# A change to a kernel

A Trainium2 kernel in Tile. Each change is traced through the code before it is run; then its result is given, and at the end why.

## The inputs

The reference program's inputs, by name, type and shape:

~~~text
x: float32 [32, 256, 256]
ctx_1024: float32 [32, 256, 256]
mask_1x1xSxS2_ik0: int32 [1, 1, 256, 256]
L0_attn_Wqa: float32 [256, 64]
L0_attn_Wqb: float32 [64, 256]
L0_attn_Wkva: float32 [256, 32]
L0_attn_Wkvb: float32 [32, 128]
L0_attn_Wout: float32 [256, 256]
L0_attn_bout: float32 [256]
L0_xattn_wq: float32 [256, 256]
L0_xattn_bq: float32 [256]
L0_xattn_wk: float32 [256, 256]
L0_xattn_bk: float32 [256]
L0_xattn_wv: float32 [256, 256]
L0_xattn_bv: float32 [256]
L0_xattn_wo: float32 [256, 256]
L0_xattn_bo: float32 [256]
L0_ffn_w1: float32 [1024, 256]
L0_ffn_b1: float32 [1024]
L0_ffn_w2: float32 [256, 1024]
L0_ffn_b2: float32 [256]
~~~

## The kernel

This version passes the check below.

~~~python
from contextlib import ExitStack
import numpy as np
import concourse.bass as bass
import concourse.tile as tile
from concourse import mybir
from concourse.masks import make_identity
from concourse._compat import with_exitstack
F32 = mybir.dt.float32
F32R = mybir.dt.float32r
BF16 = mybir.dt.bfloat16
F16 = mybir.dt.float16
F8 = mybir.dt.float8e4
I32 = mybir.dt.int32
AF = mybir.ActivationFunctionType
ALU = mybir.AluOpType
AX = mybir.AxisListType
PSUM = bass.MemoryType.PSUM
B, S, E = 32, 256, 256
H, KVH, D = 16, 4, 16
QL, KVL, FF = 64, 32, 1024
P = 128
G = 4
HB = 32
TOK = 2 * S
NI = B * S // TOK
NT = TOK // P
EC = E // P
FC = FF // P
SCALE = D ** -0.5
NEG_CAUSAL = -1.0e30
NEG_MASK = -float(2 ** 32)
HIGHEST = 3.0e38
NO_CAP = float(2 ** 100)
EPS = 1e-5
@with_exitstack
def decoder_layer(
    ctx: ExitStack,
    tc: tile.TileContext,
    x, ctxT, mask,
    w_a, w_q, w_k, w_v, w_out, b_out,
    x_wq, x_bq, x_wk, x_bk, x_wv, x_bv, x_wo, x_bo,
    f_w1, f_b1, f_w2, f_b2,
    cossin, ones2, low, sel,
    out,
):
    nc = tc.nc
    const = ctx.enter_context(tc.tile_pool(name="const", bufs=1))
    act = ctx.enter_context(tc.tile_pool(name="act", bufs=2))
    sm = ctx.enter_context(tc.tile_pool(name="sm", bufs=2))
    p_sc = ctx.enter_context(tc.tile_pool(name="p_sc", bufs=3, space=PSUM))
    p_mm = ctx.enter_context(tc.tile_pool(name="p_mm", bufs=2, space=PSUM))
    def mm_bank(name):
        return p_mm.tile([P, 512], F32, tag="mm", name=name)
    def two_banks(name):
        return p_sc.tile([P, 2, 512], F32, tag="sc", name=name)
    def fetch(t, src):
        nc.sync.dma_start(out=t, in_=src)
        return t
    def load(name, src):
        return fetch(const.tile(list(src.shape), src.dtype, name=name), src)
    def load_x(i):
        xt = act.tile([P, NT, E], F32, tag="x", name=f"x_{i}", bufs=5)
        return fetch(xt, x[i * TOK : (i + 1) * TOK, :].rearrange("(t p) e -> p t e", p=P))
    def load_ctx(i):
        ct = act.tile([P, EC, TOK], F32, tag="ctxT", name=f"ctxT_{i}", bufs=1)
        return fetch(ct, ctxT[:, i * TOK : (i + 1) * TOK].rearrange("(c p) t -> p c t", p=P))
    half = const.tile([P, NT], F32, name="half")
    nc.vector.memset(half, -0.5)
    ident = const.tile([P, P], F32, name="ident")
    make_identity(nc, ident)
    ident_r = const.tile([P, P], F32R, name="ident_r")
    nc.vector.tensor_copy(ident_r, ident)
    mask_t = act.tile([P, 2, 2, S], F32, tag="x", name="mask_t", bufs=5)
    first = load_x(0)
    wa_sb = load("wa_sb", w_a)
    bout_sb = load("bout_sb", b_out)
    wk_f = fetch(sm.tile([P, 2, E], F32, tag="hl", name="wk_f", bufs=3), w_k)
    wq_f = fetch(sm.tile([P, 2, E], F32, tag="hl", name="wq_f", bufs=3), w_q)
    cs_sb = load("cs_sb", cossin)
    wv_f = fetch(sm.tile([P, KVH * D], F32, tag="ms", name="wv_f"), w_v)
    low_sb = load("low_sb", low)
    ones2_f = fetch(sm.tile([P, P], F32, tag="nmT", name="ones2_f"), ones2)
    sel_f = fetch(act.tile([4 * H, 4, P], F32, tag="oT", name="sel_f"), sel)
    wk_s = const.tile([P, 2, E], F32R, name="wk_s")
    wq_s = [const.tile([P, 2, E], F32R, name=f"wq_{h}") for h in "hl"]
    wv_s = const.tile([P, KVH * D], F32R, name="wv_s")
    ones2_sb = const.tile([P, P], F32R, name="ones2_sb")
    sel_sb = const.tile([4 * H, 4, P], F32R, name="sel_sb")
    causal_qk = const.tile([P, S], BF16, name="causal_qk")
    mb_qk = const.tile([P, 2, S], BF16, name="mb_qk")
    cap_kq = const.tile([P, 2, S], BF16, name="cap_kq")
    keep = const.tile([P, S], BF16, name="keep")
    w2_q = const.tile([P, FC, E], F8, name="w2_q")
    b2_q = const.tile([P, E], F16, name="b2_q")
    def latent_weights():
        nc.scalar.copy(wq_s[0], wq_f)
        nc.gpsimd.tensor_tensor(wq_s[1], wq_f, wq_s[0].bitcast(F32), ALU.subtract)
        for w, f in ((wk_s, wk_f), (wv_s, wv_f)):
            hi = sm.tile(list(f.shape), F32R, tag="t", name="hi_w")
            nc.scalar.copy(hi, f)
            nc.vector.scalar_tensor_tensor(w, hi.bitcast(F32), low_sb, f, ALU.mult, ALU.add)
    def score_constants():
        nc.vector.tensor_copy(ones2_sb, ones2_f)
        nc.gpsimd.tensor_copy(sel_sb, sel_f)
        tri_f = sm.tile([P, S], F32, tag="t", name="tri_f")
        nc.gpsimd.memset(tri_f, 0.0)
        nc.gpsimd.affine_select(
            out=tri_f, in_=tri_f, compare_op=ALU.is_ge, fill=NEG_CAUSAL,
            base=P, pattern=[[-1, S]], channel_multiplier=1,
        )
        nc.vector.tensor_copy(causal_qk, tri_f)
    def striped(name, shape, n, column):
        tiles = []
        for i in range(n):
            t = const.tile(shape, F32, name=f"{name}_{i}")
            nc.gpsimd.memset(t, 0.0)
            if column is not None:
                nc.gpsimd.memset(t[:, :, :, column : column + 1], 1.0)
            tiles.append(t)
        return tiles
    maxima = [t.bitcast(F32R) for t in striped("maxima", [P, 2, 4, HB], 2, None)]
    v_self = striped("v_self", [P, NT, KVH, HB], 1, 1)[0]
    v_cross = striped("v_cross", [P, NT, H, HB], 1, 1)[0]
    mask_sb = mask_t[:, 0].bitcast(I32)
    w2_f = [
        act.tile([P, FC // 2, E], F32, tag=tag, name=f"w2_f{h}", bufs=1)
        for h, tag in enumerate(("hq", "xnF"))
    ]
    b2_f = sm.tile([P, E], F32, tag="y16", name="b2_f", bufs=1)
    later = {}
    for name, src in (
        ("xwk", x_wk), ("xbk", x_bk), ("xwv", x_wv), ("xbv", x_bv), ("wout", w_out),
        ("xwq", x_wq), ("xbq", x_bq), ("xwo", x_wo), ("xbo", x_bo), ("w1", f_w1), ("b1", f_b1),
    ):
        later[name] = (const.tile(list(src.shape), src.dtype, name=f"{name}_sb"), src)
    xwk_sb, xbk_sb, xwv_sb, xbv_sb, wout_sb, xwq_sb, xbq_sb, xwo_sb, xbo_sb, w1_sb, b1_sb = (
        t for t, _ in later.values()
    )
    def fetch_later(*names):
        for n in names:
            fetch(*later[n])
    def fetch_mask():
        fetch(mask_sb, mask.rearrange("(c p) k -> p c k", p=P))
    def fetch_w2(h):
        fetch(w2_f[h], f_w2[:, h * FC // 2 : (h + 1) * FC // 2, :])
        if h == 1:
            fetch(b2_f, f_b2)
    def cross_mask():
        masked = mask_t[:, 1]
        nc.vector.tensor_scalar(masked, mask_sb, 0.0, None, ALU.is_equal)
        allm = const.tile([P, 2], F32, name="allm")
        nc.vector.tensor_reduce(allm, masked, AX.X, ALU.min)
        keep_c = const.tile([P, 2], F32, name="keep_c")
        nc.vector.tensor_scalar(keep_c, allm, -1.0, 1.0, ALU.mult, ALU.add)
        keep_t = act.tile([P, 3, P], F32, tag="oT", name="keep_t")
        nc.vector.memset(keep_t[:, 2], 1.0)
        for c in range(2):
            nc.vector.tensor_scalar(
                masked[:, c, :], masked[:, c, :], keep_c[:, c : c + 1], NEG_MASK,
                ALU.mult, ALU.mult,
            )
            nc.vector.tensor_scalar(
                keep_t[:, c], keep_t[:, 2], keep_c[:, c : c + 1], None, ALU.mult
            )
        nc.vector.tensor_copy(mb_qk, masked)
        return masked, keep_t
    def cross_mask_rows(masked):
        ps = mm_bank("ps_mb")
        for kc in range(2):
            for qc in range(2):
                nc.tensor.transpose(
                    ps[:, kc * S + qc * P : kc * S + (qc + 1) * P],
                    masked[:, qc, kc * P : (kc + 1) * P], ident,
                )
        nc.vector.tensor_scalar(
            cap_kq.rearrange("p c q -> p (c q)"), ps, NO_CAP / -NEG_MASK, NO_CAP, ALU.mult, ALU.add
        )
    def kept_rows(keep_t):
        ps = mm_bank("ps_keep")
        for c in range(2):
            nc.tensor.matmul(
                ps[:, c * P : (c + 1) * P], keep_t[:, c], ident, start=True, stop=True
            )
        nc.vector.tensor_copy(keep, ps[:, :S])
    def values_bias():
        rows = act.tile([P, 3, P], F32, tag="oT", name="bias_rows")
        nc.vector.memset(rows[:, 2], 1.0)
        ps = mm_bank("ps_bias")
        for c in range(EC):
            nc.vector.tensor_scalar(rows[:, c], rows[:, 2], xbv_sb[:, c : c + 1], None, ALU.mult)
            nc.tensor.matmul(
                ps[:, :E], rows[:, c], xwo_sb[:, c, :], start=(c == 0), stop=(c == EC - 1)
            )
        nc.vector.tensor_tensor(xbo_sb, ps[:, :E], xbo_sb, ALU.add)
    def quantized(h):
        nc.vector.tensor_copy(
            w2_q[:, h * FC // 2 : (h + 1) * FC // 2, :], w2_f[h], saturate=False
        )
        if h == 1:
            nc.vector.tensor_copy(b2_q, b2_f)
    class Norm:
        def __init__(self, xin, name):
            self.x, self.name = xin, name
            self.stats = sm.tile([P, NT, 6], F32, tag="stats", name=f"stats_{name}")
            self.mv = sm.tile([P, NT, 2], F32, tag="mv", name=f"mv_{name}")
            self.ve = sm.tile([P, NT], F32, tag="ve", name=f"ve_{name}")
            self.rstd = sm.tile([P, NT], F32, tag="rstd", name=f"rstd_{name}")
            self.shift = sm.tile([P, NT], F32, tag="shift", name=f"shift_{name}")
            self.xn = act.tile([P, NT, E], F32, tag="xn", name=f"xn_{name}", bufs=1)
        def moments(self, t2):
            two = slice(2 * t2, 2 * t2 + 2)
            for t in range(2 * t2, 2 * t2 + 2):
                nc.vector.bn_stats(self.stats[:, t, :], self.x[:, t, :])
                nc.vector.bn_aggr(self.mv[:, t, :], self.stats[:, t, :])
            nc.gpsimd.tensor_scalar(self.ve[:, two], self.mv[:, two, 1], EPS, None, ALU.add)
            nc.gpsimd.tensor_tensor(self.rstd[:, two], self.ve[:, two], half[:, two], ALU.pow)
            nc.gpsimd.tensor_scalar(self.ve[:, two], self.mv[:, two, 0], -1.0, None, ALU.mult)
            nc.gpsimd.tensor_tensor(self.shift[:, two], self.ve[:, two], self.rstd[:, two], ALU.mult)
        def scaled(self, t2, row):
            two = slice(2 * t2, 2 * t2 + 2)
            for t in range(2 * t2, 2 * t2 + 2):
                nc.scalar.activation(
                    self.xn[:, t, :], self.x[:, t, :], AF.Identity,
                    bias=self.shift[:, t : t + 1], scale=self.rstd[:, t : t + 1],
                )
            if row is not None:
                nc.gpsimd.tensor_tensor(
                    self.x[:, two, :], self.x[:, two, :],
                    row.unsqueeze(1).to_broadcast([P, 2, E]), ALU.add,
                )
    def transposed(xn, xnT, c, name):
        ps = mm_bank(f"ps_T_{name}_{c}")
        for t in range(NT):
            nc.tensor.transpose(ps[:, t * P : (t + 1) * P], xn[:, t, c * P : (c + 1) * P], ident)
        nc.scalar.copy(xnT[:, c, :], ps)
    def spread(job, t, part, e):
        queue = nc.scalar if job.first and e == 1 else nc.sync
        queue.dma_start(out=t, in_=part[e * 64 : (e + 1) * 64])
    def queries(job, c, hl):
        for e in range(2):
            g = 2 * c + e
            t = act.tile([P, TOK], F32R, tag=f"q{g}{job.set}", name=f"q{g}_{job.name}", bufs=1)
            rows = t.bitcast(F32).rearrange("(r s) t -> s r t", s=2)
            for s in range(2):
                spread(job, rows[s], hl[:, s, :].bitcast(F32), e)
            job.q[g] = t
    def keys(job, c, hl):
        for e in range(2):
            g = 2 * c + e
            t = act.tile([P, 2, TOK], F32R, tag=f"k{g}{job.set}", name=f"k{g}_{job.name}", bufs=1)
            rows = t.bitcast(F32).rearrange("(r s) h t -> s r h t", s=2)
            for s in range(2):
                spread(job, rows[s], hl.bitcast(F32), e)
            job.k[g] = [t[:, h, :] for h in range(2)]
    def halves(name):
        return sm.tile([P, 2, TOK], F32R, tag="hl", name=f"hl_{name}", bufs=3)
    def split(name, r, n=P):
        hl = halves(name)
        nc.scalar.copy(hl[:n, 0, :], r[:n])
        nc.gpsimd.tensor_tensor(hl[:n, 1, :], r[:n], hl[:n, 0, :].bitcast(F32), ALU.subtract)
        return hl
    def rope(name, parts, a, b, r):
        ps = mm_bank(f"ps_r_{name}")
        for m in range(2):
            for n, w in enumerate(parts):
                nc.tensor.matmul(
                    ps[:, m * S : (m + 1) * S], w[:, m, :], a[:, b * S : (b + 1) * S],
                    start=(n == 0), stop=(n == len(parts) - 1),
                )
        t = sm.tile([P, 2, S], F32, tag="t", name=f"t_{name}")
        nc.vector.tensor_tensor(t, ps.rearrange("p (m s) -> p m s", m=2), cs_sb, ALU.mult)
        nc.gpsimd.tensor_tensor(r[:, b * S : (b + 1) * S], t[:, 0, :], t[:, 1, :], ALU.add)
    def dense_pair(ps, t2, lhs, w, chunks):
        for t in range(2):
            for c in range(chunks):
                o = (2 * t2 + t) * P
                nc.tensor.matmul(
                    ps[:, t * E : (t + 1) * E], lhs[:, c, o : o + P], w[:, c, :],
                    start=(c == 0), stop=(c == chunks - 1),
                )
    class Job:
        def __init__(self, name, n, causal):
            self.name, self.set, self.causal, self.first = name, n % 2, causal, n == 0
            self.q, self.k = {}, {}
            self.num = {}
            self.mx, self.nmT, self.wT = {}, {}, {}
    units = [(g, b) for g in range(G) for b in range(2)]
    turn = [0]
    def row_max(job, u):
        g, b = units[u]
        mx = maxima[turn[0] % len(maxima)]
        turn[0] += 1
        pts = [two_banks(f"s1_{job.name}_{u}_{hp}") for hp in range(2)]
        for c in range(2):
            w = (c + 1) * P if job.causal else S
            for n, k_ in enumerate(job.k[g]):
                for j in range(4):
                    r = j * HB
                    nc.tensor.matmul(
                        pts[j // 2][:, j % 2, c * S : c * S + w],
                        job.q[g][r : r + HB, b * S + c * P : b * S + (c + 1) * P],
                        k_[r : r + HB, b * S : b * S + w],
                        start=(c == 0 and n == 0), stop=(c == 1 and n == 1),
                    )
        m = sm.tile([P, 2, 4], F32, tag="m", name=f"m_{job.name}_{u}")
        for j in range(4):
            for c in range(2):
                w = (c + 1) * P if job.causal else S
                ms = sm.tile([P, S], F32, tag="ms", name=f"ms_{job.name}_{u}_{j}_{c}")
                nc.vector.tensor_tensor_reduce(
                    ms[:, :w], pts[j // 2][:, j % 2, c * S : c * S + w],
                    causal_qk[:, S - w :] if job.causal else mb_qk[:, c, :],
                    -1.0, HIGHEST, ALU.add, ALU.min, m[:, c, j : j + 1],
                )
        nc.gpsimd.tensor_copy(mx[:, :, :, 0], m)
        nc.gpsimd.tensor_tensor(
            mx[:, :, :, 1], m, mx.bitcast(F32)[:, :, :, 0], ALU.subtract
        )
        job.mx[u] = mx
    def max_rows(job, u):
        mx = job.mx.pop(u)
        ps = mm_bank(f"ps_max_{job.name}_{u}")
        for c in range(2):
            nc.tensor.matmul(
                ps[:, c * P : (c + 1) * P], mx[:, c].rearrange("p j r -> p (j r)"), ident_r,
                start=True, stop=True,
            )
        nmT = sm.tile([P, S], F32R, tag="nmT", name=f"nmT_{job.name}_{u}")
        nc.scalar.copy(nmT, ps[:, :S])
        job.nmT[u] = nmT
    waiting = []
    def catch_up():
        cap = cap_kq.rearrange("p c q -> p (c q)").unsqueeze(1).to_broadcast([P, 2, 2 * S])
        while waiting:
            wT = waiting.pop(0)
            nc.vector.tensor_tensor(wT, wT, cap, ALU.min)
    def weigh(job, u):
        g, b = units[u]
        nmT = job.nmT.pop(u)
        pts = [two_banks(f"s2_{job.name}_{u}_{hp}") for hp in range(2)]
        for c in range(2):
            q0 = c * P if job.causal else 0
            kc = slice(b * S + c * P, b * S + (c + 1) * P)
            for n in range(3):
                for j in range(4):
                    r = j * HB
                    nc.tensor.matmul(
                        pts[j // 2][:, j % 2, c * S : c * S + S - q0],
                        job.k[g][n][r : r + HB, kc] if n < 2 else ones2_sb[r : r + HB, :],
                        job.q[g][r : r + HB, b * S + q0 : (b + 1) * S]
                        if n < 2 else nmT[r : r + HB, q0:S],
                        start=(c == 0 and n == 0), stop=(c == 1 and n == 2),
                    )
        job.wT[u] = pts
    def exponential(job, u, hp):
        n = S + P if job.causal else 2 * S
        for pt in [job.wT[u][hp]]:
            wT = sm.tile([P, 2, 2 * S], F32, tag=f"wT{hp}", name=f"wT_{job.name}_{u}_{hp}", bufs=3)
            nc.scalar.activation(wT[:, :, :n], pt[:, :, :n], AF.Exp, scale=SCALE)
            if job.causal:
                for jj in range(2):
                    o = wT[:, jj, :].rearrange("p (c x) -> p c x", c=4)[:, ::2, :]
                    nc.gpsimd.affine_select(
                        out=o, in_=o, compare_op=ALU.is_ge, fill=0.0, base=0,
                        pattern=[[0, 2], [1, P]], channel_multiplier=-1,
                    )
            else:
                waiting.append(wT)
            job.wT[u][hp] = wT
    def values(job, u):
        g, b = units[u]
        av = mm_bank(f"av_{job.name}_{u}")
        wTs = job.wT.pop(u)
        for c in range(2):
            q0 = c * P if job.causal else 0
            for j in range(4):
                head = g if job.causal else 4 * g + j
                nc.tensor.matmul(
                    av[j * HB : (j + 1) * HB, q0:S],
                    job.v[:, 2 * b + c, head, :],
                    wTs[j // 2][:, j % 2, c * S : c * S + S - q0],
                    start=(c == 0), stop=(c == 1),
                )
        if b == 0:
            job.num[g] = sm.tile([P, TOK], F32, tag="num", name=f"num_{job.name}_{g}")
        nc.scalar.copy(job.num[g][:, b * S : (b + 1) * S], av[:, :S])
        if b == 1:
            gather(job, g, job.num.pop(g))
    def gather(job, g, num):
        if g == 0:
            job.oT = act.tile([P, EC, TOK], F32, tag="oT", name=f"oT_{job.name}")
            job.den = sm.tile([2 * H, S], F32, tag="den", name=f"den_{job.name}", bufs=1)
        for b in range(2):
            nc.sync.dma_start(
                out=job.den[b * H + 4 * g : b * H + 4 * g + 4, :],
                in_=num[1::HB, b * S : (b + 1) * S],
            )
        nc.sync.dma_start(
            out=job.oT[g % 2 * 64 : g % 2 * 64 + 64, g // 2, :],
            in_=num.rearrange("(r s) t -> s r t", s=2)[0],
        )
    def invert(job):
        job.rec_f = sm.tile([2 * H, S], F32, tag="rec", name=f"rec_{job.name}", bufs=1)
        nc.vector.reciprocal(job.rec_f, job.den)
    def rounded(job):
        job.rec = sm.tile([4 * H, S], F32R, tag="rechl", name=f"rechl_{job.name}", bufs=1)
        hi = job.rec[: 2 * H]
        nc.scalar.copy(hi, job.rec_f)
        nc.gpsimd.tensor_tensor(job.rec[2 * H :], job.rec_f, hi.bitcast(F32), ALU.subtract)
    def divide(job, c):
        ps = mm_bank(f"ps_d_{job.name}_{c}")
        for b in range(2):
            nc.tensor.matmul(
                ps[:, b * S : (b + 1) * S], sel_sb[:, 2 * c + b, :], job.rec,
                start=True, stop=True,
            )
        nc.vector.tensor_tensor(job.oT[:, c, :], ps, job.oT[:, c, :], ALU.mult)
    jobs, steps = [], []
    order = [("a", 0), ("a", 1)]
    for i in range(NI - 2):
        order += [("x", i), ("a", i + 2)]
    order += [("x", NI - 2), ("x", NI - 1)]
    where = {}
    for n, (kind, i) in enumerate(order):
        job = Job(f"{kind}{i}", n, kind == "a")
        where[kind, i] = (8 * n, job)
        steps += [(job, u) for u in range(8)]
    places = {}
    def at(pos, fn, rank=0):
        places.setdefault(round(2 * pos), []).append((rank, fn))
    def entries(i):
        s0, ja = where["a", i]
        c0, jx = where["x", i]
        st = {}
        tight = i in (0, NI - 1)
        def load():
            st["x"] = first if i == 0 else load_x(i)
        def ln(name, t2, pos, pos2):
            def moments():
                if t2 == 0:
                    st["norm"] = Norm(st["x"], f"{name}{i}")
                st["norm"].moments(t2)
            def scaled():
                st["norm"].scaled(t2, {"a": bout_sb, "x": xbo_sb, "f": None}[name])
            at(pos + (0 if name == "a" else 0.5), moments, 1)
            at(pos2, scaled, 1)
        def tr(name):
            def run():
                tag = "xnF" if name == "f" else "xnT"
                st["xnT"] = act.tile([P, EC, TOK], F32, tag=tag, name=f"xnT_{name}{i}", bufs=1)
                for c in range(EC):
                    transposed(st["norm"].xn, st["xnT"], c, f"{name}{i}")
            return run
        def lat():
            ps = mm_bank(f"ps_lat_{i}")
            for c in range(EC):
                nc.tensor.matmul(
                    ps[: QL + KVL, :], wa_sb[:, c, :], st["xnT"][:, c, :],
                    start=(c == 0), stop=(c == EC - 1),
                )
            n = QL + KVL
            r = sm.tile([P, TOK], F32, tag="r", name=f"rlat_{i}")
            nc.scalar.copy(r[:n], ps[:n])
            hl = split(f"lat_{i}", r, n).bitcast(F32)
            st["lq"] = sm.tile([P, TOK], F32R, tag="lq", name=f"lq_{i}", bufs=1)
            st["lk"] = sm.tile([P, TOK], F32R, tag="lk", name=f"lk_{i}", bufs=1)
            for s in range(4):
                nc.sync.dma_start(
                    out=st["lk"].bitcast(F32)[s * KVL : (s + 1) * KVL], in_=hl[QL:n, s % 2, :]
                )
            for s in range(2):
                nc.sync.dma_start(
                    out=st["lq"].bitcast(F32)[s * QL : (s + 1) * QL], in_=hl[:QL, s, :]
                )
        def rotated(kind, c, pos):
            def run():
                r = st[kind, c] = sm.tile([P, TOK], F32, tag="r", name=f"r{kind}_{i}_{c}")
                parts = [w[:, :, c * P : (c + 1) * P] for w in (wq_s if kind == "q" else [wk_s])]
                for b in range(2):
                    rope(f"{kind}{i}_{c}_{b}", parts, st["l" + kind], b, r)
            def behind():
                (keys if kind == "k" else queries)(ja, c, split(f"{kind}{i}_{c}", st[kind, c]))
            at(pos, run)
            at(pos + 0.5, behind, 1)
        def value():
            ja.v = v_self
            ps = mm_bank(f"ps_v_{i}")
            for t in range(NT):
                nc.tensor.matmul(
                    ps[:, t * KVH * D : (t + 1) * KVH * D],
                    st["lk"][:, t * P : (t + 1) * P], wv_s, start=True, stop=True,
                )
            nc.scalar.copy(
                ja.v[:, :, :, 0::2],
                ps[:, : NT * KVH * D].rearrange("p (t h d) -> p t h d", t=NT, h=KVH),
            )
        def out_proj(job, w, t2):
            def run():
                ps = mm_bank(f"ps_o_{job.name}_{t2}")
                dense_pair(ps, t2, job.oT, w, EC)
                y = st["x"][:, 2 * t2 : 2 * t2 + 2, :].rearrange("p t e -> p (t e)")
                nc.vector.tensor_tensor(y, ps, y, ALU.add)
            return run
        def ctx_in():
            st["ctx"] = load_ctx(i)
        def xkey(c, pos):
            def run():
                ps = mm_bank(f"ps_xk_{i}_{c}")
                for k in range(EC):
                    nc.tensor.matmul(
                        ps, xwk_sb[:, k, c * P : (c + 1) * P], st["ctx"][:, k, :],
                        start=(k == 0), stop=(k == EC - 1),
                    )
                r = st["xk", c] = sm.tile([P, TOK], F32, tag="r", name=f"rxk_{i}_{c}")
                nc.scalar.activation(r, ps, AF.Identity, bias=xbk_sb[:, c : c + 1])
            at(pos, run)
            at(pos + 0.5, lambda: keys(jx, c, split(f"xk{i}_{c}", st["xk", c])), 1)
        def xvalue(t2):
            def run():
                jx.v = v_cross
                ps = mm_bank(f"ps_xv_{i}_{t2}")
                dense_pair(ps, t2, st["ctx"], xwv_sb, EC)
                for t in range(2):
                    nc.scalar.copy(
                        jx.v[:, 2 * t2 + t, :, 0::2],
                        ps[:, t * E : (t + 1) * E].rearrange("p (h d) -> p h d", h=H),
                    )
            return run
        def xquery(c, pos):
            def run():
                ps = mm_bank(f"ps_xq_{i}_{c}")
                for k in range(EC):
                    nc.tensor.matmul(
                        ps, xwq_sb[:, k, c * P : (c + 1) * P], st["xnT"][:, k, :],
                        start=(k == 0), stop=(k == EC - 1),
                    )
                r = st["x", c] = sm.tile([P, TOK], F32, tag="r", name=f"rx_{i}_{c}")
                nc.scalar.activation(r, ps, AF.Identity, bias=xbq_sb[:, c : c + 1])
                rb = r.rearrange("p (b s) -> p b s", b=2)
                nc.gpsimd.tensor_tensor(
                    rb, rb, keep.unsqueeze(1).to_broadcast([P, 2, S]), ALU.mult
                )
            at(pos, run)
            at(pos + 0.5, lambda: queries(jx, c, split(f"xq{i}_{c}", st["x", c])), 1)
        def hidden(f):
            def run():
                if f == 0:
                    st["hq"] = act.tile([P, FC, TOK], F8, tag="hq", name=f"hq_{i}", bufs=1)
                ps = mm_bank(f"ps_h_{i}_{f}")
                for c in range(EC):
                    nc.tensor.matmul(
                        ps, w1_sb[:, c, f * P : (f + 1) * P], st["xnT"][:, c, :],
                        start=(c == 0), stop=(c == EC - 1),
                    )
                nc.scalar.activation(
                    st["hq"][:, f, :], ps, AF.Relu, bias=b1_sb[:, f : f + 1], saturate=False
                )
            return run
        def final(t2, pos):
            def run():
                ps = mm_bank(f"ps_y_{i}_{t2}")
                dense_pair(ps, t2, st["hq"], w2_q, FC)
                y16 = sm.tile([P, 2, E], F16, tag="y16", name=f"y16_{i}_{t2}", bufs=1)
                nc.vector.tensor_tensor(
                    y16, ps.rearrange("p (t e) -> p t e", t=2),
                    b2_q.unsqueeze(1).to_broadcast([P, 2, E]), ALU.add,
                )
                y = st["x"][:, 2 * t2 : 2 * t2 + 2, :]
                nc.gpsimd.tensor_tensor(y, y, y16, ALU.add)
            def store():
                o = i * TOK + 2 * t2 * P
                nc.sync.dma_start(
                    out=out[o : o + 2 * P, :].rearrange("(t p) e -> p t e", p=P),
                    in_=st["x"][:, 2 * t2 : 2 * t2 + 2, :],
                )
            at(pos, run)
            at(pos + 0.5, store, 1)
        if i == 0:
            p = dict(load=-16, m=(-14, -13.5), n=(-13, -12.5), tr=-12, lat=-11, k=(-9, 0.5), q=(-8, 1.5), v=2.5)
        elif i == 1:
            p = dict(load=-20, m=(-8, -7), n=(-7.5, -6.5), tr=-6, lat=-5, k=(-3.5, -1.5), q=(-2.5, -0.5), v=2.5)
        else:
            p = dict(load=-27, m=(-20, -18), n=(-16.5, -15.5), tr=-14, lat=-13, k=(-11.5, -6.5), q=(-10.5, -5.5), v=1)
        at(s0 + p["load"], load)
        for c in range(2):
            ln("a", c, s0 + p["m"][c], s0 + p["n"][c])
        at(s0 + p["tr"], tr("a"))
        at(s0 + p["lat"], lat)
        for c in range(EC):
            for kind in "kq":
                rotated(kind, c, s0 + p[kind][c])
        at(s0 + p["v"], value)
        if i in (0, NI - 1):
            p = dict(inv=11.5, div=12.5, o=(13, 13.5), n=(13.5, 14), tr=14.5, q=(-1, -0.5), k=(-5, -4), ctx=-8, v=(3.5, 4))
            if i == 0:
                p.update(ctx=-13, v=(-2, 0))
        else:
            p = dict(inv=12, div=14.5, o=(15.5, 16.5), n=(18.5, 18.5), tr=20, q=(-3, -1), k=(-8, 1), ctx=-13, v=(-2, 0))
            if i == NI - 2:
                p.update(k=(-8, -1.5), v=(-2, -0.5))
        p.update({
            NI - 2: dict(inv2=13, div2=14.5, o2=(15.5, 16.5), n2=(16.5, 17.5), tr2=18, h=[18.5 + f / 2 for f in range(FC)], y=(23.5, 24)),
            NI - 1: dict(inv2=12.5, div2=14, o2=(14.5, 15), n2=(15, 15.5), tr2=16.5, h=[17 + f / 2 for f in range(FC)], y=(21, 21.5)),
        }.get(i, dict(inv2=13, div2=14.5, o2=(15.5, 16.5), n2=(16.5, 17.5), tr2=18, h=(19, 19.5, 20, 20.5, 21, 21.5, 22, 23), y=(25.5, 26.5))))
        at(s0 + p["inv"], lambda: invert(ja), 1)
        at(s0 + p["inv"] + 0.5, lambda: rounded(ja), 1)
        at(c0 + p["ctx"], ctx_in)
        at(c0 + p["inv2"], lambda: invert(jx), 1)
        at(c0 + p["inv2"] + 0.5, lambda: rounded(jx), 1)
        for c in range(EC):
            at(s0 + p["div"], lambda c=c: divide(ja, c))
            at(s0 + p["o"][c], out_proj(ja, wout_sb, c))
            ln("x", c, s0 + p["o"][c], s0 + p["n"][c])
            xquery(c, c0 + p["q"][c])
            xkey(c, c0 + p["k"][c])
            at(c0 + p["v"][c], xvalue(c))
            at(c0 + p["div2"], lambda c=c: divide(jx, c))
            at(c0 + p["o2"][c], out_proj(jx, xwo_sb, c))
            ln("f", c, c0 + p["o2"][c], c0 + p["n2"][c])
            final(c, c0 + p["y"][c])
        at(s0 + p["tr"], tr("x"))
        at(c0 + p["tr2"], tr("f"))
        for f in range(FC):
            at(c0 + p["h"][f], hidden(f))
    for i in range(NI):
        entries(i)
    at(-11.5, latent_weights)
    at(-9.5, score_constants)
    at(-1, fetch_mask)
    at(0.5, lambda: fetch_later("xwk", "xbk", "xwv", "xbv"))
    at(2.5, lambda: fetch_later("wout", "xwq", "xbq", "xwo", "xbo"))
    for h in range(2):
        at(4 + h, lambda h=h: fetch_w2(h))
    at(6, lambda: fetch_later("w1", "b1"))
    found = []
    at(4, lambda: found.extend(cross_mask()))
    at(5, lambda: cross_mask_rows(found[0]))
    at(5.5, lambda: kept_rows(found[1]))
    at(6.5, values_bias)
    for h in range(2):
        at(7.5 + h, lambda h=h: quantized(h))
    ctx.enter_context(tc.manual_schedule(engines={mybir.EngineType.PE, mybir.EngineType.DVE, mybir.EngineType.Activation, mybir.EngineType.Pool, mybir.EngineType.SP}))
    n = len(steps)
    sums = {}
    for k, (job, u) in enumerate(steps):
        sums.setdefault(k + (3 if job.causal else 4), []).append((job, u))
    for p in range(min(places), max(places) + 1):
        s, b = p // 2, p % 2
        got = lambda lag: steps[s - lag] if s >= 0 and 0 <= s - lag < n else None
        if b == 0:
            if got(0):
                row_max(*got(0))
            if got(1):
                max_rows(*got(1))
        else:
            if got(2):
                weigh(*got(2))
                exponential(*got(2), 0)
            for unit in sums.get(s, []):
                values(*unit)
            if got(2):
                exponential(*got(2), 1)
        for rank in range(2):
            for r, fn in places.get(p, []):
                if r == rank:
                    fn()
            if b == 0 and rank == 0:
                catch_up()
def _column(b):
    return np.ascontiguousarray(b.reshape(-1, P).T)
def _chunks(w):
    return np.ascontiguousarray(w.reshape(-1, P, w.shape[1]).transpose(1, 0, 2))
def _swap(w):
    return w.reshape(w.shape[0], -1, 2)[:, :, ::-1].reshape(w.shape)
def _both(w):
    return np.ascontiguousarray(np.stack([w, _swap(w)], axis=1))
def _constants():
    inv = (np.float32(1.0) / np.float32(10000.0) ** (np.arange(0, D, 2, dtype=np.float32) / np.float32(D))).astype(np.float32)
    f = np.outer(np.arange(S, dtype=np.float32), inv).astype(np.float32)
    cs = np.zeros((P // D, D, 2, S), np.float32)
    c, s = np.cos(f).T, np.sin(f).T
    cs[:, 0::2, 0], cs[:, 1::2, 0] = c, c
    cs[:, 0::2, 1], cs[:, 1::2, 1] = -s, s
    sel = np.zeros((2, 2, 2, 8, 2, 2, 8, D), np.float32)
    for b in range(2):
        for c in range(2):
            for h in range(8):
                sel[:, b, c, h, c, b, h] = 1.0
    low = np.zeros((P, 1), np.float32)
    low[2 * KVL :] = -1.0
    ones2 = np.zeros((4, HB, P), np.float32)
    ones2[:, :2] = 1.0
    return {"cossin": cs.reshape(P, 2, S), "ones2": ones2.reshape(P, P), "low": low, "sel": sel.reshape(4 * H, 4, P)}
def _layout(a):
    wkvb = a["L0_attn_Wkvb"].reshape(KVL, KVH, D, 2)
    every = lambda b: np.ascontiguousarray(np.broadcast_to(b, (P, b.shape[0])))
    return {
        "x": a["x"].reshape(B * S, E),
        "ctxT": np.ascontiguousarray(a["ctx_1024"].reshape(B * S, E).T),
        "mask": a["mask_1x1xSxS2_ik0"].reshape(S, S),
        "w_a": _chunks(np.concatenate([a["L0_attn_Wqa"], a["L0_attn_Wkva"]], axis=1)),
        "w_q": np.tile(_both(a["L0_attn_Wqb"]), (2, 1, 1)),
        "w_k": np.tile(_both(np.repeat(wkvb[..., 0], H // KVH, axis=1).reshape(KVL, H * D)), (4, 1, 1)),
        "w_v": np.tile(wkvb[..., 1].reshape(KVL, KVH * D), (4, 1)),
        "w_out": _chunks(a["L0_attn_Wout"]),
        "b_out": every(a["L0_attn_bout"]),
        "x_wq": _chunks(a["L0_xattn_wq"].T),
        "x_bq": _column(a["L0_xattn_bq"]),
        "x_wk": _chunks(a["L0_xattn_wk"].T),
        "x_bk": _column(a["L0_xattn_bk"]),
        "x_wv": _chunks(a["L0_xattn_wv"].T),
        "x_bv": _column(a["L0_xattn_bv"]),
        "x_wo": _chunks(a["L0_xattn_wo"].T),
        "x_bo": every(a["L0_xattn_bo"]),
        "f_w1": _chunks(a["L0_ffn_w1"].T),
        "f_b1": np.ascontiguousarray(a["L0_ffn_b1"].reshape(FC, P).T),
        "f_w2": _chunks(a["L0_ffn_w2"].T),
        "f_b2": every(a["L0_ffn_b2"]),
        **_constants(),
    }
def kernel(**inputs):
    import concourse.bacc as _bacc
    from concourse.bass_utils import run_bass_kernel_spmd as _run
    arrays = _layout({k: np.asarray(v) for k, v in inputs.items()})
    nc = _bacc.Bacc("TRN2", target_bir_lowering=False, num_devices=1)
    feeds, args = {}, []
    for name, v in arrays.items():
        v = np.ascontiguousarray(v)
        feeds[f"in_{name}"] = v
        args.append(
            nc.dram_tensor(f"in_{name}", v.shape, mybir.dt.from_np(v.dtype), kind="ExternalInput").ap()
        )
    args.append(nc.dram_tensor("out_y", (B * S, E), F32, kind="ExternalOutput").ap())
    with tile.TileContext(nc) as tc:
        decoder_layer(tc, *args)
    r = _run(nc, [feeds], core_ids=[0])
    return r.results[0]["out_y"].reshape(B, S, E)
~~~

## The check

Each version is built for the chip and then run in the instruction-level simulator with its race detector on. The run must end, and the outputs must be finite and agree with the reference within bounds. A version can fail by a data race, a semaphore race, a deadlock, NaN or inf, wrong values, a read of memory that it has not written, or a refusal by the build. The simulator fills memory that was never written with NaN and refuses most reads of bytes that still belong to an earlier tile. Tile gives a tile its slot at its first write; tiles of one tag take their slots in the order in which the code first writes them, while other ready work may be reordered; a deadlock over slots is found when the kernel is built.

## Change 1, to the kernel above

~~~diff
--- before.py
+++ after.py
@@ -62,7 +62,10 @@
         xt = act.tile([P, NT, E], F32, tag="x", name=f"x_{i}", bufs=5)
         return fetch(xt, x[i * TOK : (i + 1) * TOK, :].rearrange("(t p) e -> p t e", p=P))
     def load_ctx(i):
-        ct = act.tile([P, EC, TOK], F32, tag="ctxT", name=f"ctxT_{i}", bufs=1)
+        ct = act.tile(
+            [P, EC, TOK], F32, name=f"ctxT_{i}",
+            **(dict(tag="x", bufs=5) if i == NI - 1 else dict(tag="ctxT", bufs=1)),
+        )
         return fetch(ct, ctxT[:, i * TOK : (i + 1) * TOK].rearrange("(c p) t -> p c t", p=P))
     half = const.tile([P, NT], F32, name="half")
     nc.vector.memset(half, -0.5)
@@ -201,11 +204,11 @@
     class Norm:
         def __init__(self, xin, name):
             self.x, self.name = xin, name
-            self.stats = sm.tile([P, NT, 6], F32, tag="stats", name=f"stats_{name}")
-            self.mv = sm.tile([P, NT, 2], F32, tag="mv", name=f"mv_{name}")
-            self.ve = sm.tile([P, NT], F32, tag="ve", name=f"ve_{name}")
-            self.rstd = sm.tile([P, NT], F32, tag="rstd", name=f"rstd_{name}")
-            self.shift = sm.tile([P, NT], F32, tag="shift", name=f"shift_{name}")
+            self.stats = sm.tile([P, NT, 6], F32, tag="stats", name=f"stats_{name}", bufs=3)
+            self.mv = sm.tile([P, NT, 2], F32, tag="mv", name=f"mv_{name}", bufs=3)
+            self.ve = sm.tile([P, NT], F32, tag="ve", name=f"ve_{name}", bufs=3)
+            self.rstd = sm.tile([P, NT], F32, tag="rstd", name=f"rstd_{name}", bufs=3)
+            self.shift = sm.tile([P, NT], F32, tag="shift", name=f"shift_{name}", bufs=3)
             self.xn = act.tile([P, NT, E], F32, tag="xn", name=f"xn_{name}", bufs=1)
         def moments(self, t2):
             two = slice(2 * t2, 2 * t2 + 2)
@@ -415,11 +418,11 @@
                 start=True, stop=True,
             )
         nc.vector.tensor_tensor(job.oT[:, c, :], ps, job.oT[:, c, :], ALU.mult)
-    jobs, steps = [], []
-    order = [("a", 0), ("a", 1)]
-    for i in range(NI - 2):
-        order += [("x", i), ("a", i + 2)]
-    order += [("x", NI - 2), ("x", NI - 1)]
+    steps = []
+    order = [("a", 0), ("a", 1), ("a", 2), ("x", 0), ("x", 1)]
+    for i in range(3, NI - 1):
+        order += [("a", i), ("x", i - 1)]
+    order[-1:] = [("a", NI - 1), ("x", NI - 3), ("x", NI - 2), ("x", NI - 1)]
     where = {}
     for n, (kind, i) in enumerate(order):
         job = Job(f"{kind}{i}", n, kind == "a")
@@ -432,7 +435,6 @@
         s0, ja = where["a", i]
         c0, jx = where["x", i]
         st = {}
-        tight = i in (0, NI - 1)
         def load():
             st["x"] = first if i == 0 else load_x(i)
         def ln(name, t2, pos, pos2):
@@ -575,12 +577,16 @@
                 )
             at(pos, run)
             at(pos + 0.5, store, 1)
-        if i == 0:
-            p = dict(load=-16, m=(-14, -13.5), n=(-13, -12.5), tr=-12, lat=-11, k=(-9, 0.5), q=(-8, 1.5), v=2.5)
-        elif i == 1:
-            p = dict(load=-20, m=(-8, -7), n=(-7.5, -6.5), tr=-6, lat=-5, k=(-3.5, -1.5), q=(-2.5, -0.5), v=2.5)
-        else:
-            p = dict(load=-27, m=(-20, -18), n=(-16.5, -15.5), tr=-14, lat=-13, k=(-11.5, -6.5), q=(-10.5, -5.5), v=1)
+        p = dict(load=-27, m=(-20, -18), n=(-16.5, -15.5), tr=-14, lat=-13, k=(-11.5, -6.5), q=(-10.5, -5.5), v=1)
+        p.update({
+            0: dict(load=-16, m=(-14, -13.5), n=(-13, -12.5), tr=-12, lat=-11, k=(-9, 0.5), q=(-8, 1.5), v=2.5),
+            1: dict(load=-20, m=(-8, -7), n=(-7.5, -6.5), tr=-6, lat=-5, k=(-3.5, -1.5), q=(-2.5, -0.5), v=2.5),
+            2: dict(load=-19, m=(-11, -10), n=(-9.5, -8.5), tr=-8, lat=-7, k=(-5.5, -2.5), q=(-4.5, -1.5), v=2.5),
+            4: dict(n=(-15, -14.5)),
+            5: dict(load=-23),
+            NI - 2: dict(v=-4),
+            NI - 1: dict(load=-20, m=(-17, -15), n=(-13.5, -12.5), tr=-12, lat=-11, k=(-9.5, -5.5), q=(-8.5, -4.5), v=2.5),
+        }.get(i, {}))
         at(s0 + p["load"], load)
         for c in range(2):
             ln("a", c, s0 + p["m"][c], s0 + p["n"][c])
@@ -590,18 +596,17 @@
             for kind in "kq":
                 rotated(kind, c, s0 + p[kind][c])
         at(s0 + p["v"], value)
-        if i in (0, NI - 1):
-            p = dict(inv=11.5, div=12.5, o=(13, 13.5), n=(13.5, 14), tr=14.5, q=(-1, -0.5), k=(-5, -4), ctx=-8, v=(3.5, 4))
-            if i == 0:
-                p.update(ctx=-13, v=(-2, 0))
-        else:
-            p = dict(inv=12, div=14.5, o=(15.5, 16.5), n=(18.5, 18.5), tr=20, q=(-3, -1), k=(-8, 1), ctx=-13, v=(-2, 0))
-            if i == NI - 2:
-                p.update(k=(-8, -1.5), v=(-2, -0.5))
+        p = dict(inv=12, div=14.5, o=(15.5, 16.5), n=(18.5, 18.5), tr=20, q=(-3, -1), k=(-8, 1), ctx=-13, v=(-2, 0))
+        p.update(inv2=13, div2=14.5, o2=(15.5, 16.5), n2=(16.5, 17.5), tr2=18, h=(19, 19.5, 20, 20.5, 21, 21.5, 22, 23), y=(25.5, 26.5))
+        eight = lambda pos: [pos + f / 2 for f in range(FC)]
         p.update({
-            NI - 2: dict(inv2=13, div2=14.5, o2=(15.5, 16.5), n2=(16.5, 17.5), tr2=18, h=[18.5 + f / 2 for f in range(FC)], y=(23.5, 24)),
-            NI - 1: dict(inv2=12.5, div2=14, o2=(14.5, 15), n2=(15, 15.5), tr2=16.5, h=[17 + f / 2 for f in range(FC)], y=(21, 21.5)),
-        }.get(i, dict(inv2=13, div2=14.5, o2=(15.5, 16.5), n2=(16.5, 17.5), tr2=18, h=(19, 19.5, 20, 20.5, 21, 21.5, 22, 23), y=(25.5, 26.5))))
+            0: dict(ctx=-21, k=(-8, -4), v=(-3, -2), inv2=12, div2=13.5, o2=(14.5, 15), n2=(15.5, 16), tr2=16.5, h=eight(17.5), y=(22.5, 23.5)),
+            1: dict(ctx=-9, k=(-6, -4), v=(3.5, 4)),
+            2: dict(ctx=-11, div=18.5, o=(19.5, 20.5), n=(26.5, 26.5), tr=28),
+            NI - 3: dict(k=(-8, -5), v=(-3, -2), inv2=12, div2=13.5, o2=(14.5, 15), n2=(15.5, 16), tr2=16.5, h=eight(17), y=(21.5, 22)),
+            NI - 2: dict(ctx=-9, k=(-7, -5), v=(3.5, 4), inv2=12, div2=13.5, o2=(14.5, 15), n2=(15.5, 16), tr2=16.5, h=eight(17), y=(22.5, 23)),
+            NI - 1: dict(ctx=-14, k=(-7, -5), v=(3.5, 4), inv2=12, div2=13.5, o2=(14, 14.5), n2=(14.5, 15), tr2=16, h=eight(17.5), y=(22, 22.5)),
+        }.get(i, {}))
         at(s0 + p["inv"], lambda: invert(ja), 1)
         at(s0 + p["inv"] + 0.5, lambda: rounded(ja), 1)
         at(c0 + p["ctx"], ctx_in)
~~~

### Trace

1. The diff, hunk by hunk.
 - `load_ctx`: ctxT_15 moves from tag "ctxT" (1 slot) to tag "x" (5 slots).
 - `Norm`: stats, mv, ve, rstd and shift go from 2 slots to 3.
 - `order`: jobs are resequenced; `jobs` goes.
 - `tight` goes.
 - First `p` table: load, norm, transpose, latent, key, query and value positions.
 - Second `p` table: ctx, xkey, xvalue, division, projection, norm and FFN positions. These decide reuse of x, xn, xnT, xnF, hq, lq/lk, q/k, oT, den, rec, r, v_self and v_cross.

2. The order. NI = 16. The loop ends in x13, which `order[-1:]` replaces, giving a0 a1 a2 x0 x1 a3 x2 a4 … x12 a14 a15 x13 x14 x15: 5+24-1+4 = 32 jobs, each once. Starts: a0 0, a1 8, a2 16, a_i 16i-8 for 3..14, a15 224; x0 24, x1 32, x_i 16i+16 for 2..12, x13 232, x14 240, x15 248. `n % 2` still alternates the q/k sets. `tight` and `jobs` have no remaining reader.

3. Space. "ctxT" and "x" tiles are both 4096 bytes per partition. The total is close, so it is added with 32-byte rounding: const 51456, act 98304, sm 61952 before. The third slots add 96+4·32 = 224. New total 211936, against about 208 KiB usable (224 KiB less 16 KiB scratch, as the Trainium skill's SBUF page states). It fits with about 900 bytes spare. PSUM stays at 3·2+2 = 8 banks.

4. Tag "x". Loads: x0 -16, x1 -12, x2 -3, mask -1, x3 13, x4 29, x5 49, x6 61, then 16i-35, x15 204, ctxT_15 234. Mask's last read is at 5. Last stores: x0 48, x1 59, x2 75, then 16i+43 to x12 235. x5 (49) follows x0's store (48), x6 (61) follows 59, x14 (189) follows x9's 187, x15 (204) follows x10's 203, and ctxT_15 (234) follows x11's 219. At most five tiles live.

5. Tag "ctxT". Load and last read: 0: 3, 22; 1: 23, 36; 2: 37, 49; 3: 51, 65; 12: 195, 209; 13: 219, 230; 14: 231, 244. No tile is loaded before its predecessor's last read. ctxT_15 is read from 241 to 252 in its own slot.

6. xn, one slot, written at scaled and read last at tr: a1 0.5–2, a2 6.5–8, x0 18.5–20, a3 23.5–26, x1 26.5–28, f0 39.5–40.5, a4 41–42, x2 42.5–44, f1 48.5–50, a5 55.5–58. End: f11 208.5–210, a15 210.5–212, x13 218.5–220, f12 224.5–226, x14 234.5–236, x15 242.5–244, f13 247.5–248.5, f14 255.5–256.5, f15 262.5–264. Disjoint. Statistics: a4 lives 36–41.5, x2 36–42.5, f0 39–40, so three are live; the third slot serves that. For f15 moments and scaled share position 262.5 and rank, but `at(..., moments, 1)` is appended first.

7. xnT: a2 8–9, x0 20–23, a3 26–27, x1 28–31, a4 42–43, x2 44–47, a15 212–213, x13 220–231, x14 236–239, x15 244–247. xnF and hq: f0 40.5–45 and 41.5–47.5; f1 50–55 and 51–58.5; f12's hq 227–234.5; f13 249–254; f14 257–263; f15 265.5–270.5. No overlaps.

8. lq/lk, one slot each. Does a new latent arrive before the old one is read? a1: lat 3 after value 2.5. a2: lat 9, but `value` of a1 is at 10.5. This is an inversion: the `lk` DMA on sync waits for a PE read later in the code. Could PE need a DMA stuck behind it? From 9 to 10.5, PE runs attention on a0 and a1; a1's q and k were sent by 8, and num's previous gathers by 6.5. The only later sync DMAs there are lq and a0's gather at 10.5, which this attention does not read. At 10.5, `places` holds value(1) before a2's first rope because `entries(1)` runs first. PE therefore releases lk_1 before it asks for lk_2: a stall, no cycle. Later: a3 27 after 18.5, a4 43 after 41, a14 203 after 201, a15 213 after a14's value at 212.

9. q/k slots. Weigh of job n-2 last reads group 1 at start-10.5 and group 3 at start-6.5. The default key split at start-11 precedes the first by half a step. For a3 sync waits from 29 to 29.5 for x0's weigh; x0's last q went out at 23.5, so PE arrives. The other new key entries are later: a2 -5 and -2, x0 -7.5 and -3.5, x1 -5.5 and -3.5, a15 -9 and -5, x13 -7.5 and -4.5, x14 and x15 -6.5 and -4.5. All precede their row_max reads at 0 and +4.

10. r, two slots, held from a run to the split half a step later. A third claimant would block Activation or Pool ahead of its own split. Dense places: 28 x1k, 28.5 a3k, 29 x1q, 29.5 a3q; 44.5, 45, 45.5; 49, 49.5. Any two neighbouring half-steps hold two; the lat at 27, 43 and 213 is alone.

11. v_self is one tile, so code order carries meaning. a1 and a2 are written at +2.5, the half-step of the previous job's last `values`, which is emitted before `places`; first use is +3.5. a14 is written at 212, after a13's last read at 210.5; a15 at 226.5 against 226.5, values first. v_cross: x1 35.5 against x0's 35.5, x14 243.5 against 243.5, x15 251.5 against 251.5, values first; x2 46 after 43.5; x13 229 after 219.5. First uses are at +4.5, after both xvalue calls.

12. oT: a2 20.5 after a0's 16.5; x0 29.5 after 24.5; x1 37.5 after a2's 36.5; a3 44.5 after 39; a15 228.5 after 224.5; x13 237.5 after 232.5; x15 253.5 after 247. rec: a2 divides at 34.5, x0 rounds at 36.5; a15 divides at 238.5, x13 rounds at 244.5. den: x1's invert at 45 follows a3's DMA at 44.5; sync waits on DVE, whose row maxima use operands already sent. x0's invert at 36 precedes x1's gather at 37.5.

13. Values. For x2, out_proj 35.5 and 36.5, moments 36 and 37, and the bias add at 42.5 precede its cross projection at 63.5. Gathers end before every invert, and each store follows its final add by half a step. New operands are the same kinds in the same memories.

14. Weighing. The riskiest new access is the lk_2 DMA at 9 against a1's `value` at 10.5; the insertion order of `value` before the rope at 10.5 closes it. Space is tight but adds up. No fault remains, so the forecast is a pass.

Verdict before the run: it passes the check (chance of passing: 87 in 100).

### Result

The version passed the check. It also gave the right result on a Trainium2 chip.

## Why change 1 passed

A near version deadlocked:

~~~text
DeadlockException: Deadlock detected!
Tile lk_15_24616 (needed by I-24617, InstDMACopy from kernel.py::470) is waiting for a slot of tag 'lk' of pool 'sm' (bufs=1); all of that tag's slots are held by lk_14_23425.
If the tiles on a line above must be live at the same time, raise bufs= for their tag or give some of them another tag.
  line 738, in kernel: with tile.TileContext(nc) as tc:
~~~

From that version to this one:

~~~diff
--- before.py
+++ after.py
@@ -585,4 +585,5 @@
             4: dict(n=(-15, -14.5)),
             5: dict(load=-23),
+            NI - 2: dict(v=-4),
             NI - 1: dict(load=-20, m=(-17, -15), n=(-13.5, -12.5), tr=-12, lat=-11, k=(-9.5, -5.5), q=(-8.5, -4.5), v=2.5),
         }.get(i, {}))
~~~

The near version broke at a reuse of `lk`, which has `bufs=1`. With `a14` and `a15` now adjacent, they start at 216 and 224. `lat=-11` puts `lk_15`'s DMAs at 213, and `k=(-9.5, -5.5)` puts the first key rope of `a15` on PE at 214.5. `lk_14` is last read by `value()`.

The line `NI - 2: dict(v=-4),` puts that read at 212, before both. The default `v=1` puts it at 217. PE is under `tc.manual_schedule`, so it would reach the rope first. The rope needs `lk_15`, and `lk_15` needs the slot that the later `value()` releases. The message names `lk_15` waiting for tag `lk`, held by `lk_14`. It does not name the PE rope, so that half of the cycle is likely.

Moving `value()` early is also safe for the shared `v_self`: `a13`'s last `values` is at 210.5 and `a14`'s first at 219.5. Another close pair is `a1` and `a2`. `lk_2`'s DMAs come at 9, and `value()` of `a1` shares 10.5 with `a2`'s first rope, but `entries(1)` inserts it first.

The kernel before the change had `a15` start 16 after `a14`, so `lat=-13` came two steps after `v=1`. The deciding rule, that the last read of a one-slot tag's old tile must be issued before the first instruction on the same in-order engine that needs its successor, comes from the code and the message.

The trace in hindsight. Step 8 decided it: "a15 213 after a14's value at 212" is the pair the near version broke, though step 14 ranked the `a1`/`a2` pair as riskiest. Its count "num's previous gathers by 6.5" holds for the slot in question: `num` has two slots, and the tile of group 3 of `a0`, first written at 9.5, takes the slot of group 1, gathered at 6.5. The third gather of `a0` is at 8.5, also ahead of the DMAs at 9. Step 4 puts the load of `x0` at -16, which is false: `first = load_x(0)` issues it in the set-up code and the entry at -16 only names the tile. The load is earlier than counted, so no reuse changes. The byte total in step 3 recounts to 211936. The result settles that this total fits, that the stall at 9 to 10.5 forms no cycle, and that the key split of `a3` waiting from 29 to 29.5 does not either.

To carry over. When jobs are reordered under a fixed schedule, check for each one-slot tag that the last read of the old tile is issued before the first instruction on the same engine that needs the new tile, above all where two jobs of one kind become adjacent.
